# A change to a kernel

A Trainium2 kernel in Tile for eight cores. Each change is traced through the code before it is run; then its result is given, and at the end why.

## The inputs

From the reference program:

~~~python
kernel_name = 'mk_vit_tower_cls_d1_tok_img1024_r4_d35e48'
~~~

The reference program's inputs, by name, type and shape, before any split over the cores:

~~~text
x: bfloat16 [4, 512, 256, 4]
cls_tok: bfloat16 [1, 1, 256]
L0_tok_W0: bfloat16 [512, 256]
L0_tok_W1: bfloat16 [512, 256]
L0_tok_Wo: bfloat16 [256, 512]
L0_attn_Wq1: bfloat16 [256, 256]
L0_attn_Wq2: bfloat16 [256, 256]
L0_attn_Wk1: bfloat16 [256, 256]
L0_attn_Wk2: bfloat16 [256, 256]
L0_attn_Wv: bfloat16 [256, 512]
L0_attn_Wc: bfloat16 [512, 256]
L0_attn_lq1: bfloat16 [16, 16]
L0_attn_lk1: bfloat16 [16, 16]
L0_attn_lq2: bfloat16 [16, 16]
L0_attn_lk2: bfloat16 [16, 16]
L0_ffn_router_w: bfloat16 [64, 256]
L0_ffn_correction_bias: bfloat16 [64]
L0_ffn_up_w: bfloat16 [64, 256, 128]
L0_ffn_down_w: bfloat16 [64, 128, 256]
L0_ffn_shared_up_w: bfloat16 [256, 512]
L0_ffn_shared_down_w: bfloat16 [512, 256]
~~~

## The kernel

This version passes the check below. Parts that the changes do not touch are left out, as marked.

~~~python
import contextlib
import math
import ml_dtypes
import numpy as np
import concourse.bass as bass
import concourse.tile as tile
from concourse import mybir
BF = mybir.dt.bfloat16
F32 = mybir.dt.float32
ALU = mybir.AluOpType
ACTF = mybir.ActivationFunctionType
AX = mybir.AxisListType
LAMBDA_INIT = 0.8 - 0.6 * math.exp(-0.3 * (2 - 1))
LN_EPS = 1e-5
NEG = -1.0e30
BIGMASK = 3.0e38
SAFE = 40.0
BSCALE = 33.0
def input_shard_spec():
    return {"x": (("core_a", "core_b"), None, None, None)}
def _consts():
    ident = np.eye(128, dtype=np.float32)
# ... lines 23 to 36 left out
    mm = np.zeros((2, 128, 64), np.float32)
# ... lines 38 to 58 left out
def kernel(tc, ins, outs):
    nc = tc.nc
    PE, ACT, DVE, POOL, SP = nc.tensor, nc.scalar, nc.vector, nc.gpsimd, nc.sync
    out = outs[0]
    mm = PE.matmul
# ... lines 64 to 69 left out
    with contextlib.ExitStack() as es:
        wp = es.enter_context(tc.sbuf_pool(name="wp", bufs=1))
        ps = es.enter_context(tc.psum_pool(name="ps", bufs=1))
        dr = es.enter_context(tc.tile_pool(name="dr", bufs=1, space=bass.MemoryType.DRAM))
        def PS(dtype=F32):
            return ps.tile([128, 2, 512 if dtype == F32 else 1024], dtype, tag="s", bufs=2, name="pss")
        def P1(shape, dtype=F32, tag="p", name="psx"):
            return ps.tile(shape, dtype, tag=tag, bufs=2 if tag == "p" else 1, name=name + tag)
        def W(shape, dtype, name, tag=None):
            return wp.tile(shape, dtype, name=name, tag=tag or name, bufs=1)
        stt = W([128, st_np.shape[1]], BF, "stt")
        ptt = W([128, pt_np.shape[2]], BF, "ptt")
        rows = W([128, 129], F32, "rows")
        x_sb = W([128, 4, 1024], BF, "x_sb", "t8")
        xv = ins["x"][0].rearrange("(n two) d e -> two n (d e)", two=2)
        wall = W([128, 3, 1024], BF, "wall", "w8")
        w0 = wall[:, 0, :].rearrange("p (t d) -> p t d", t=4)
        w1 = wall[:, 1, :].rearrange("p (t d) -> p t d", t=4)
        wo = wall[:, 2, :].rearrange("p (t e) -> p t e", t=2)
        def xload(eng, H, o):
            p_ = par if o == 0 else 1 - par
            eng.dma_start(
                out=x_sb[:, 2 * H + o, :],
                in_=xv[bass.ds(p_, 1), 128 * H : 128 * H + 128, :].rearrange("o n f -> (o n) f"),
            )
# ... lines 95 to 125 left out
        SP.dma_start(out=cbias[:], in_=ins["L0_ffn_correction_bias"].rearrange("(o f) -> o f", o=1).broadcast_to([128, 64]))
        su = W([128, 2, 512], BF, "su")
        SP.dma_start(out=su[:], in_=ins["L0_ffn_shared_up_w"].rearrange("(p t) e -> p t e", t=2))
        sd = W([128, 4, 256], BF, "sd")
        SP.dma_start(out=sd[:], in_=ins["L0_ffn_shared_down_w"].rearrange("(t p) e -> p t e", p=128))
        wu = W([128, 64, 256], BF, "wu")
        wd = W([128, 64, 256], BF, "wd")
        uv = ins["L0_ffn_up_w"].rearrange("e (p t) i -> p e (t i)", t=2)
        dv = ins["L0_ffn_down_w"].rearrange("e i d -> i e d")
        for dst, v in ((wu, uv), (wd, dv)):
            for g in range(4):
                s = slice(16 * g, 16 * g + 16)
# ... lines 138 to 149 left out
        for _ in range(10):
            mm(out=pz[:], lhsT=wz[:, 0:128], rhs=wz[:], start=True, stop=True)
        wqp = W([128, 2, 8, 4, 32], BF, "wqp")
        wkp = W([128, 2, 8, 4, 32], BF, "wkp")
# ... lines 154 to 160 left out
        LI = 1.0 - LAMBDA_INIT
# ... lines 162 to 175 left out
        for a, pre in enumerate(("Wq", "Wk")):
            pgr = P1([128, 4, 128])
            for s_ in range(2):
                for hf in range(2):
                    for kt in range(2):
                        w_ = wn[pre + str(s_ + 1)][:, kt, 128 * hf : 128 * hf + 128]
                        mm(out=pgr[:, 2 * s_ + hf, :], lhsT=w_, rhs=w_, start=kt == 0, stop=kt == 1)
            for i in range(4):
                r_ = slice(32 * i, 32 * i + 32)
                DVE.tensor_reduce(out=grs[r_, a, :], in_=pgr[r_, :, r_], axis=AX.X, op=ALU.add, apply_absolute_value=True)
        grm = W([128, 2], BF, "grm")
        DVE.tensor_reduce(out=grm[:], in_=grs[:], axis=AX.X, op=ALU.max)
        pf = P1([1, 2, 128], BF, tag="m")
        for a in range(2):
            PE.transpose(out=pf[:, a, :], in_=grm[:, a : a + 1], identity=ident)
        fl = W([1, 2], F32, "fl")
        DVE.tensor_reduce(out=fl[:], in_=pf[:], axis=AX.X, op=ALU.max)
        fbb = W([1, 1], BF, "fbb")
        DVE.tensor_tensor(out=fbb[:], in0=fl[:, 0:1], in1=fl[:, 1:2], op=ALU.add)
        fli = W([1, 1], mybir.dt.int32, "fli")
        DVE.tensor_scalar(out=fli[:], in0=fbb[:], scalar1=SAFE / BSCALE, scalar2=None, op0=ALU.is_gt)
        pnb = P1([128, 1], tag="m")
        mm(out=pnb[:], lhsT=augr, rhs=fbb[:], start=True, stop=True)
        nb = W([128, 1], F32, "nb")
        DVE.tensor_copy(out=nb[:], in_=pnb[:])
        negm = W([128, 8, 256], BF, "negm")
        POOL.tensor_copy(out=negm[:].rearrange("p t c -> p (t c)"), in_=nb[:].broadcast_to([128, 2048]))
        wallt = W([128, 3, 2, 512], BF, "wallt")
        w0t, w1t, xt = (wallt[:, i] for i in range(3))
        wot = W([128, 4, 256], BF, "wot")
        def ecopy(eng, o, i):
            if eng is ACT:
                ACT.copy(out=o, in_=i)
            else:
                DVE.tensor_copy(out=o, in_=i)
        xs = x_sb[:].rearrange("p j (d e) -> p j d e", e=4)
        pwt = PS(BF)[:].rearrange("p a (k t f) -> p a k t f", k=2, t=4)
        for a, wsrc in enumerate((w0, w1)):
            for kt in range(2):
                for t in range(4):
                    PE.transpose(out=pwt[:, a, kt, t, :], in_=wsrc[:, t, kt * 128 : kt * 128 + 128], identity=ident)
        for a in range(2):
            ACT.copy(out=wallt[:, a], in_=pwt[:, a].rearrange("p k t f -> p k (t f)"))
        def at(H, n, k=0):
            return slice(n * H + k, n * H + k + n) if isinstance(H, int) else bass.ds(n * H + k, n)
        def xtr(H):
            pt = P1([128, 2, 2, 128], BF)
            for o in range(2):
                for kt in range(2):
                    PE.transpose(out=pt[:, kt, o, :], in_=xs[:, slice(2 * H + o, 2 * H + o + 1) if isinstance(H, int) else bass.ds(2 * H + o, 1), kt * 128 : kt * 128 + 128, 0].rearrange("p o c -> p (o c)"), identity=ident)
            DVE.tensor_copy(out=xt[:, :, at(H, 256)], in_=pt[:].rearrange("p k j f -> p k (j f)"))
        hid = W([128, 4, 512], BF, "hid")
        grelu = W([128, 4, 512], BF, "grelu")
        def mlp(H):
            c = at(H, 256)
            for e2 in range(2):
                es_ = slice(2 * e2, 2 * e2 + 2)
                pgu = PS()[:].rearrange("p a (e c) -> p a e c", e=2)
                pg, pu = pgu[:, 0], pgu[:, 1]
                for w_, p_ in ((w0t, pg), (w1t, pu)):
                    for u in range(2):
                        et = 2 * e2 + u
                        for kt in range(2):
                            i_ = mm(out=p_[:, u, :], lhsT=w_[:, kt, et * 128 : et * 128 + 128], rhs=xt[:, kt, c], start=kt == 0, stop=kt == 1)
                            if u == 0 and kt == 0 and isinstance(H, int):
                                tc.keep_in_program_order(i_)
                ACT.activation(out=grelu[:, es_, c], in_=pg, func=ACTF.Relu)
                DVE.tensor_tensor(out=hid[:, es_, c], in0=pu, in1=grelu[:, es_, c], op=ALU.mult)
        def wotr():
            pt = P1([128, 4, 2, 128], BF)
            for et in range(4):
                for dt in range(2):
                    PE.transpose(out=pt[:, et, dt, :], in_=wo[:, dt, et * 128 : et * 128 + 128], identity=ident)
            for k, eng in enumerate((ACT, DVE)):
                ecopy(eng, wot[:, 2 * k : 2 * k + 2], pt[:, 2 * k : 2 * k + 2].rearrange("p e d f -> p e (d f)"))
        def rstd_from_var(dst, var, n, scale=1.0, bias=None):
            ACT.activation(out=dst, in_=var, func=ACTF.Ln, scale=scale, bias=(bias if bias is not None else eps_t)[0:n, :])
            ACT.activation(out=dst, in_=dst, func=ACTF.Exp, scale=-0.5)
        mhalf = W([128, 4], F32, "mhalf")
        POOL.memset(mhalf[:], -0.5)
        def rstd_pool(dst, var, n, eps):
            POOL.tensor_scalar(out=dst, in0=var, scalar1=eps, scalar2=None, op0=ALU.add)
            w_ = dst.shape[1]
            POOL.tensor_tensor(out=dst, in0=dst, in1=mhalf[0:n, 0:w_] if len(dst.shape) == 2 else mhalf[0:n, 0:w_].unsqueeze(2), op=ALU.pow)
        hnt = W([128, 2, 512], BF, "hnt")
        def lnh_a(H, x_=""):
            st = []
            for o in range(2):
                bn = W([128, 6], F32, f"bn{x_ or H}{o}")
                mv = W([128, 2], F32, f"mv{x_ or H}{o}")
                ph = P1([128, 256])
                for et in range(4):
                    hc = slice(256 * H + 128 * o, 256 * H + 128 * o + 128) if isinstance(H, int) else bass.ds(256 * H + 128 * o, 128)
                    mm(out=ph[:], lhsT=hid[:, et, hc], rhs=wot[:, et, :], start=et == 0, stop=et == 3)
                DVE.bn_stats(out=bn[:], in_=ph[:])
                DVE.bn_aggr(out=mv[:], in_=bn[:])
                st.append((ph, mv))
            return st
        def lnh_r(H, st, x_=""):
            hn = wp.tile([128, 2, 256], BF, tag="hn", bufs=2, name="hnx")
            rss = [W([128, 1], F32, f"rs{x_ or H}{o}") for o in range(2)]
            nb_ = W([128, 1], F32, f"nbb{x_ or H}")
            for o in range(2):
                rstd_from_var(rss[o][:], st[o][1][:, 1:2], 128)
            (ph0, mv0), (ph1, mv1) = st
            DVE.tensor_scalar(out=hn[:, 0, :], in0=ph0[:], scalar1=mv0[:, 0:1], scalar2=rss[0][:], op0=ALU.subtract, op1=ALU.mult)
            DVE.scalar_tensor_tensor(out=nb_[:], in0=mv1[:, 0:1], scalar=-1.0, in1=rss[1][:], op0=ALU.mult, op1=ALU.mult)
            ACT.activation(out=hn[:, 1, :], in_=ph1[:], func=ACTF.Identity, scale=rss[1][:], bias=nb_[:])
            return hn
        def lnh_b(H, hn):
            ho = hnt[:, :, at(H, 256)].rearrange("p k (a o i) -> p k o a i", o=2, i=64)
            for o in range(2):
                pt = P1([128, 2, 128], BF)
                for kt in range(2):
                    PE.transpose(out=pt[:, kt, :], in_=hn[:, o, kt * 128 : kt * 128 + 128], identity=ident)
                ecopy((DVE, ACT)[o], ho[:, :, o], pt[:].rearrange("p k (a i) -> p k a i", i=64))
        def lnh(H, x_=""):
            lnh_b(H, lnh_r(H, lnh_a(H, x_), x_))
        q2 = W([128, 8, 256], BF, "q2")
        hnt_own = hnt[:].rearrange("p k (j c) -> p k j c", c=128)[:, :, :, 0:64]
        def qproj(H, t4s=(0, 1)):
            for t4 in t4s:
                pq = P1([128, 4, 128])
                for u in range(4):
                    for kt in range(2):
                        mm(
                            out=pq[:, u, :].rearrange("p (j c) -> p j c", c=64),
                            lhsT=wqp[:, kt, 4 * t4 + u, :, :].rearrange("p a b -> p (a b)"),
                            rhs=hnt_own[:, kt, 2 * H : 2 * H + 2, :],
                            start=kt == 0,
                            stop=kt == 1,
                        )
                ts_ = slice(4 * t4, 4 * t4 + 4)
                o = q2[:, ts_, 128 * H : 128 * H + 128]
                DVE.scalar_tensor_tensor(out=o, in0=pq, scalar=0.25, in1=negm[:, ts_, 128 * H : 128 * H + 128], op0=ALU.mult, op1=ALU.add)
        def kproj(H, *t2s):
            for t2 in t2s:
                pk = P1([128, 2, 256])
                for u in range(2):
                    for kt in range(2):
                        mm(
                            out=pk[:, u, :],
                            lhsT=wkp[:, kt, 2 * t2 + u, :, :].rearrange("p a b -> p (a b)"),
                            rhs=hnt[:, kt, 256 * H : 256 * H + 256],
                            start=kt == 0,
                            stop=kt == 1,
                        )
                o = kt_sb[:, 2 * t2 : 2 * t2 + 2, 256 * H : 256 * H + 256]
                if t2 % 2 == 0:
                    ACT.activation(out=o, in_=pk[:], func=ACTF.Identity, bias=rows[:, 0:1])
                else:
                    DVE.tensor_scalar(out=o, in0=pk[:], scalar1=rows[:, 0:1], scalar2=None, op0=ALU.add)
        bnc = W([1, 6], F32, "bnc")
        mvc = W([1, 2], F32, "mvc")
# ... lines 330 to 332 left out
        bdk = W([128, 8, 32], BF, "bdk")
        def clskey():
            tc.keep_in_program_order(DVE.bn_stats(out=bnc[:], in_=cls[:]))
            DVE.bn_aggr(out=mvc[:], in_=bnc[:])
            rstd_from_var(rsc[:], mvc[:, 1:2], 1)
            DVE.tensor_scalar(out=hnc[:], in0=cls[:], scalar1=mvc[:, 0:1], scalar2=rsc[:], op0=ALU.subtract, op1=ALU.mult)
        def clskey_b(x_=""):
            pt = P1([128, 2, 2], BF, tag="m")
            for kt in range(2):
                PE.transpose(out=pt[:, kt, 0:1], in_=hnc[:, kt * 128 : kt * 128 + 128], identity=ident[0:1, 0:1])
            DVE.tensor_copy(out=hnct[:], in_=pt[:, :, 0])
            pkc = P1([128, 8], tag="m")
            for t in range(8):
                for kt in range(2):
                    mm(out=pkc[:, t : t + 1], lhsT=wkp[:, kt, t, :, :].rearrange("p a b -> p (a b)"), rhs=hnct[:, kt : kt + 1], start=kt == 0, stop=kt == 1)
            kcs = W([128, 8], F32, "kcs" + x_)
            DVE.tensor_scalar(out=kcs[:], in0=pkc[:], scalar1=rows[:, 0:1], scalar2=None, op0=ALU.add)
            DVE.tensor_tensor(
                out=bdk[:],
                in0=kcs[:].unsqueeze(2).broadcast_to([128, 8, 32]),
                in1=bdm.rearrange("p (t c) -> p t c", c=32),
                op=ALU.mult,
            )
        xtr(0)
        pz2 = PS()[:, 0]
        for _ in range(3):
            tc.keep_in_program_order(mm(out=pz2, lhsT=wz[:, 0:128], rhs=wz[:], start=True, stop=True))
        unsafe = nc.values_load(fli[0:1, 0:1], min_val=0, max_val=1)
        with tc.If(unsafe > 0):
            wotr()
            with tc.For_i(0, 2) as Hr:
                xtr(Hr)
                mlp(Hr)
                lnh(Hr, "f")
            clskey()
            clskey_b("f")
            mx = W([128, 2, 32], F32, "mx")
            maug = W([128, 2, 8, 4, 32], BF, "maug", "kt8")
            POOL.memset(maug[:], 0.0)
            scs = W([128, 2, 32], F32, "scs")
            with tc.For_i(0, 8) as t:
# ... lines 374 to 382 left out
                kf = W([128, 512], BF, "kf", "xf")
                DVE.tensor_scalar(out=qf[:], in0=pq[:], scalar1=0.25, scalar2=None, op0=ALU.mult)
                ACT.copy(out=kf[:], in_=pk[:])
                for H in range(2):
                    psc = P1([128, 4], tag="m")
                    mm(out=psc[:], lhsT=qf[:, H * 128 : H * 128 + 128], rhs=bdk[:, bass.ds(t, 1), bass.ds(4 * t, 4)].rearrange("p o c -> p (o c)"), start=True, stop=True)
                    DVE.tensor_copy(out=scs[:, H, bass.ds(4 * t, 4)], in_=psc[:])
                    nk = 256 * (H + 1)
                    for i in range(4):
                        p1 = P1([128, nk])
                        r_ = slice(32 * i, 32 * i + 32)
                        mm(out=p1[:], lhsT=qf[r_, H * 128 : H * 128 + 128], rhs=kf[r_, 0:nk], start=True, stop=False)
                        mm(out=p1[:, nk - 256 : nk], lhsT=ident, rhs=mask1, start=False, stop=True)
                        DVE.tensor_reduce(out=mx[:, H, bass.ds(4 * t + i, 1)], in_=p1[:], axis=AX.X, op=ALU.max)
            for H in range(2):
                DVE.tensor_tensor(out=mx[:, H, :], in0=mx[:, H, :], in1=scs[:, H, :], op=ALU.max)
                DVE.tensor_scalar(
                    out=maug[:, H, :, :, 16:17], in0=mx[:, H, :].rearrange("p (t i o) -> p t i o", i=4, o=1), scalar1=-1.0, scalar2=None, op0=ALU.mult
                )
            for t in range(8):
# ... lines 403 to 406 left out
        kt_sb = W([128, 8, 512], BF, "kt_sb", "kt8")
        mlp(0)
        wotr()
        xtr(1)
        rwt = W([128, 2, 64], BF, "rwt")
        def rwtr():
            ptw = P1([128, 2, 64], BF, tag="m")
            for kt in range(2):
                PE.transpose(out=ptw[:, kt, :], in_=rw[:, kt::2], identity=ident[0:64, 0:64])
            DVE.tensor_copy(out=rwt[:], in_=ptw[:])
        def psum_pool(dst, src, w, name):
            while w > 1:
                w //= 2
                o = dst if w == 1 else W([128, 2, 16, w], F32, f"{name}{w}", {16: "yt", 8: "h2"}.get(w, f"hs{w}"))[:]
                tc.keep_in_program_order(POOL.tensor_tensor(out=o, in0=src[:, :, :, 0:w], in1=src[:, :, :, w : 2 * w], op=ALU.add))
                src = o
        wv = W([128, 2, 512], BF, "wv")
        wvm = W([128, 2, 16], F32, "wvm")
        def vproj(H):
            pv = PS()
            for k in range(2):
                j = 2 * H + k
                for kt in range(2):
                    mm(out=pv[:, k, :], lhsT=hnt[:, kt, j * 128 : j * 128 + 128], rhs=wv[:, kt, :], start=kt == 0, stop=kt == 1)
            ACT.copy(out=va[:, 2 * H : 2 * H + 2, :, 0:32], in_=pv[:].rearrange("p k (h c) -> p k h c", c=32))
        lp = W([128, 2, 256], F32, "lp")
        ls = W([128, 2, 16], F32, "ls")
        le = W([128, 2, 16], F32, "le")
        nlam = W([128, 16], F32, "nlam")
        def lam():
            tc.keep_in_program_order(ACT.activation(out=le[:], in_=ls[:], func=ACTF.Exp))
            DVE.scalar_tensor_tensor(out=nlam[:], in0=le[:, 1, :], scalar=-LAMBDA_INIT, in1=le[:, 0, :], op0=ALU.add, op1=ALU.subtract)
        def clsval():
            pvc = P1([32, 512], tag="m")
            for kt in range(2):
                mm(out=pvc[:], lhsT=hnct[:, kt : kt + 1].broadcast_to([128, 32]), rhs=wv[:, kt, :], start=kt == 0, stop=kt == 1)
            vcs = W([32, 512], F32, "vcs", "wvn")
            ACT.copy(out=vcs[:], in_=pvc[:])
            for s in range(2):
                e_s = eye32.rearrange("p (h s) -> p h s", s=2)[:, :, s : s + 1]
                POOL.tensor_tensor(
                    out=bdv[0:32, :, s, 0:32],
                    in0=vcs[:].rearrange("p (h c) -> p h c", c=32),
                    in1=e_s.broadcast_to([32, 16, 32]),
                    op=ALU.mult,
                )
                POOL.tensor_copy(out=bdv[0:32, :, s, 32:33], in_=e_s)
        pT1s = [W([128, 2, 4, 512], BF, f"pTb{i}", tg) for i, tg in enumerate(("t8", "w8"))]
        for i in range(2):
            DVE.memset(pT1s[i][:, :, :, 0:64], 0.0)
# ... lines 457 to 459 left out
        pa = P1([128, 2, 256], tag="a")
        def clsscores(H):
            psc = P1([32, 128], tag="m")
            for t in range(8):
                mm(out=psc[:], lhsT=bdk[:, t, :], rhs=q2[:, t, 128 * H : 128 * H + 128], start=t == 0, stop=t == 7)
            ACT.activation(out=pct[0:32, 128 * H : 128 * H + 128], in_=psc[:], func=ACTF.Exp)
        def resid(H):
            for et in range(4):
                mm(
                    out=pa[:, H, :], lhsT=hid[:, et, H * 256 : H * 256 + 128], rhs=wot[:, et, :], start=(H == 0 and et == 0), stop=False, skip_group_check=True
                )
        def HT(n):
            H, tt = divmod(n, 4)
            return H, tt, (pT0s if H == 0 else pT1s)[tt % 2], 2 * H + 1
        def unit(n, k):
            H, tt, pT, nb_ = HT(n)
            nc_ = 64 + 128 * nb_
            s_ = PS()
            pr = k % 2
            us = (0, 1) if H == 0 else (k // 2,)
            off = 0
            for u in us:
                t = 2 * tt + u
                for j in (nb_,) + tuple(range(nb_)):
                    w_ = 64 if j == nb_ else 128
                    for e in range(2):
                        r_ = slice(32 * (2 * pr + e), 32 * (2 * pr + e) + 32)
                        mm(
                            out=s_[:, e, off : off + w_],
                            lhsT=kt_sb[r_, t, 128 * j : 128 * j + 128],
                            rhs=q2[r_, t, 128 * H + 128 - w_ : 128 * H + 128],
                            start=True,
                            stop=True,
                        )
                    off += w_
            if H == 0:
                ACT.activation(out=pT[:, 2 * pr : 2 * pr + 2, :, 64:256], in_=s_[:, :, 0 : 2 * nc_].rearrange("p s (t c) -> p s t c", t=2), func=ACTF.Exp)
            else:
                ACT.activation(out=pT[:, us[0], 2 * pr : 2 * pr + 2, 64:512], in_=s_[:, :, 0:nc_], func=ACTF.Exp)
        def mask(n, k, eng):
            H, tt, pT, nb_ = HT(n)
            if H == 0:
                dg = pT[:, 2 * k : 2 * k + 2].rearrange("p i t (g c) -> p (i t) g c", c=64)[:, :, 1:3, :]
            else:
                dg = pT[:, k].rearrange("p i (g c) -> p i g c", c=64)[:, :, 1::5, :]
            eng.tensor_tensor(out=dg, in0=dg, in1=mask01.unsqueeze(1).unsqueeze(1).broadcast_to([128, 4, 2, 64]), op=ALU.min)
        ST = [dict() for _ in range(8)]
        def pv(n):
            H, tt, pT, nb_ = HT(n)
            c = slice(128 * H, 128 * H + 128)
            ng = nb_ + 1
            py = P1([128, 2, 4, 33])
            ST[n]["py"] = py
            for u in range(2):
                t = 2 * tt + u
                mm(
                    out=py[:, u].rearrange("p s c -> p (s c)"), lhsT=pct[:, c], rhs=bdv_f[:, t * 132 : t * 132 + 132], start=u == 0, stop=False, skip_group_check=True
                )
            for u in range(2):
                for g in range(ng):
                    for i in range(4):
                        mm(
                            out=py[:, u, i, :],
                            lhsT=(pT[:, i, u] if H == 0 else pT[:, u, i])[:, 128 * ((g + 1) % ng) : 128 * ((g + 1) % ng) + 128],
                            rhs=va[:, g, 4 * tt + 2 * u + i // 2, :],
                            start=False,
                            stop=g == ng - 1,
                            skip_group_check=True,
                        )
        def comb(n):
            H, tt, pT, nb_ = HT(n)
            pyv = ST[n]["py"][:].rearrange("p t s c -> p (t s) c")
            rec = wp.tile([128, 8], F32, tag="rec", bufs=2, name="rec")
            DVE.reciprocal(out=rec[:], in_=pyv[:, :, 32])
            recv = rec[:].rearrange("p (h s) -> p h s", s=2)
            DVE.tensor_tensor(out=recv[:, :, 1], in0=recv[:, :, 1], in1=nlam[:, 4 * tt : 4 * tt + 4], op=ALU.mult)
            yn = wp.tile([128, 8, 32], F32, tag="yn", bufs=2, name="yn")
            DVE.tensor_tensor(out=yn[:], in0=pyv[:, :, 0:32], in1=rec[:].unsqueeze(2).broadcast_to([128, 8, 32]), op=ALU.mult)
            ynv = yn[:].rearrange("p (h s) c -> p h s c", s=2)
            y = wp.tile([128, 4, 32], F32, tag="ycur", bufs=3, name="ycur")
            DVE.tensor_tensor(out=y[:], in0=ynv[:, :, 0, :], in1=ynv[:, :, 1, :], op=ALU.add)
            sq = wp.tile([128, 4, 32], F32, tag="sq", bufs=2, name="sq")
            (DVE if n == 7 else POOL).tensor_tensor(out=sq[:], in0=y[:], in1=y[:], op=ALU.mult)
            ST[n]["y"], ST[n]["sq"] = y, sq
        def ssr(n):
            ss = wp.tile([128, 4], F32, tag="ss", bufs=3, name="ss")
            DVE.tensor_reduce(out=ss[:], in_=ST[n]["sq"][:], axis=AX.X, op=ALU.add)
            ST[n]["ss"] = ss
        def ybf(n):
            ss, y = ST[n]["ss"], ST[n]["y"]
            rstd_from_var(ss[:], ss[:], 128, bias=epsh)
            yb = wp.tile([128, 4, 32], BF, tag="yb", bufs=3, name="yb")
            DVE.scalar_tensor_tensor(
                out=yb[:], in0=y[:], scalar=LI * math.sqrt(32.0), in1=ss[:].unsqueeze(2).broadcast_to([128, 4, 32]), op0=ALU.mult, op1=ALU.mult
            )
            ST[n]["yb"] = yb
        def trp(n):
            H, tt, pT, nb_ = HT(n)
            ptr = P1([128, 128], BF, tag="m")
            PE.transpose(out=ptr[:], in_=ST[n]["yb"][:].rearrange("p h c -> p (h c)"), identity=ident)
            DVE.tensor_copy(out=yt[:, tt, 128 * H : 128 * H + 128], in_=ptr[:])
        def wcm(n):
            H, tt, pT, nb_ = HT(n)
            mm(out=pa[:, H, :], lhsT=yt[:, tt, 128 * H : 128 * H + 128], rhs=wc[:, tt, :], start=False, stop=tt == 3, skip_group_check=True)
        cq = {}
        def clsq_a():
            pvt = P1([128, 4], tag="m")
            for ct in range(4):
                for kt in range(2):
                    mm(out=pvt[:, ct : ct + 1], lhsT=wv[:, kt, 128 * ct : 128 * ct + 128], rhs=hnct[:, kt : kt + 1], start=kt == 0, stop=kt == 1)
            nlt = W([128, 4, 4], F32, "nlt")
            DVE.tensor_tensor(
                out=nlt[:], in0=nlam[:].rearrange("p (a b) -> p a b", b=4), in1=hsel.unsqueeze(1).broadcast_to([128, 4, 4]), op=ALU.mult
            )
            ol = W([128, 4], F32, "ol")
            DVE.tensor_reduce(out=ol[:], in_=nlt[:], axis=AX.X, op=ALU.add)
            ycl = W([128, 4], F32, "ycl")
            DVE.scalar_tensor_tensor(out=ycl[:], in0=ol[:], scalar=1.0, in1=pvt[:], op0=ALU.add, op1=ALU.mult)
            sqc = W([128, 4], F32, "sqc")
            DVE.tensor_tensor(out=sqc[:], in0=ycl[:], in1=ycl[:], op=ALU.mult)
            cq["y"], cq["sq"] = ycl, sqc
        def clsq_b():
            ycl, sqc = cq["y"], cq["sq"]
            pvr = P1([128, 4], tag="m")
            mm(out=pvr[:], lhsT=ones32, rhs=sqc[:], start=True, stop=True)
            ssc = W([128, 4], F32, "ssc")
            rstd_from_var(ssc[:], pvr[:], 128)
            DVE.scalar_tensor_tensor(out=yt[:, :, 256:257], in0=ycl[:].unsqueeze(2), scalar=LI, in1=ssc[:].unsqueeze(2), op0=ALU.mult, op1=ALU.mult)
        def clsq_c():
            pc = P1([1, 256], tag="m")
            for ct in range(4):
                mm(out=pc[:], lhsT=yt[:, ct, 256:257], rhs=wc[:, ct, :], start=ct == 0, stop=ct == 3)
            DVE.tensor_tensor(out=h2[0:1, 2, :], in0=pc[:], in1=cls[:], op=ALU.add)
            ln2_a(2)
        NTS = (129, 128)
        xf = W([128, 3, 256], BF, "xf")
        xfts = [W([128, 2, 130], BF, f"xft{H}") for H in range(2)]
        def ln2_a(q):
            n = 128 if q < 2 else 1
            src = pa[:, q, :] if q < 2 else h2[0:1, 2, :]
            bn2 = W([128, 6], F32, f"bn2{q}")
            mv2 = W([128, 2], F32, f"mv2{q}")
            rs2 = W([128, 1], F32, f"rs2{q}")
            DVE.bn_stats(out=bn2[0:n, :], in_=src)
            DVE.bn_aggr(out=mv2[0:n, :], in_=bn2[0:n, :])
            rstd_from_var(rs2[0:n, :], mv2[0:n, 1:2], n)
            DVE.tensor_scalar(out=xf[0:n, q, :], in0=src, scalar1=mv2[0:n, 0:1], scalar2=rs2[0:n, :], op0=ALU.subtract, op1=ALU.mult)
        def ln2_b(H):
            pt = P1([128, 2, 130], BF, tag="m")
            for kt in range(2):
                PE.transpose(out=pt[:, kt, 0:128], in_=xf[:, H, kt::2], identity=ident)
                if H == 0:
                    PE.transpose(out=pt[:, kt, 128:129], in_=xf[0:1, 2, kt::2], identity=ident[0:1, 0:1])
            DVE.tensor_copy(out=xfts[H][:, :, 0 : NTS[H]], in_=pt[:, :, 0 : NTS[H]])
            ACT.copy(out=h2[:, H, :], in_=pa[:, H, :])
        BIG = -3.0e38
        cbss = [None, None]
        def route(H):
            nq = 2 - H
            xft = xfts[H]
            def lvl(shape, name, dtype=F32):
                return W(shape, dtype, f"{name}_{H}", "rt_" + name)
            ns = [128, 1][:nq]
            ee = lvl([128, nq, 64], "ee")
            pl = P1([128, 2, 64], tag="m")
            for q in range(nq):
                for kt in range(2):
                    l = xft[:, kt, 0:128] if q == 0 else xft[:, kt, 128:129].broadcast_to([128, 128])
                    mm(out=pl[:, q, :], lhsT=l, rhs=rwt[:, kt, :], start=kt == 0, stop=kt == 1)
            sc = lvl([128, nq, 64], "sc")
            ACT.activation(out=ee[:], in_=pl[:, 0:nq, :], func=ACTF.Exp, scale=-1.0)
            ACT.activation(out=ee[:], in_=ee[:], func=ACTF.Ln, bias=1.0)
            ACT.activation(out=sc[:], in_=ee[:], func=ACTF.Exp, scale=-1.0)
            sfc = lvl([128, nq, 64], "sfc")
            DVE.tensor_tensor(out=sfc[:], in0=sc[:], in1=cbias[:].unsqueeze(1).broadcast_to([128, nq, 64]), op=ALU.add)
            yield
            sv = sfc[:].rearrange("p q (g e) -> p (q g) e", e=8)
            G = 8 * nq
            hi, lo = lvl([128, G, 4], "hi1"), lvl([128, G, 4], "lo1")
            DVE.tensor_tensor(out=hi[:], in0=sv[:, :, 0:4], in1=sv[:, :, 4:8], op=ALU.max)
            DVE.tensor_tensor(out=lo[:], in0=sv[:, :, 0:4], in1=sv[:, :, 4:8], op=ALU.min)
            w = 4
            while w > 1:
                w //= 2
                nh, x2, l2, nl = (lvl([128, G, w], f"{a}{w}") for a in ("nh", "x2", "l2", "nl"))
                DVE.tensor_tensor(out=nh[:], in0=hi[:, :, 0:w], in1=hi[:, :, w : 2 * w], op=ALU.max)
                DVE.tensor_tensor(out=x2[:], in0=hi[:, :, 0:w], in1=hi[:, :, w : 2 * w], op=ALU.min)
                DVE.tensor_tensor(out=l2[:], in0=lo[:, :, 0:w], in1=lo[:, :, w : 2 * w], op=ALU.max)
                DVE.tensor_tensor(out=nl[:], in0=x2[:], in1=l2[:], op=ALU.max)
                hi, lo = nh, nl
            gs = lvl([128, nq, 8], "gs")
# ... lines 651 to 656 left out
            for q in range(nq):
                DVE.max(out=g8[:, q, :], in_=gs[:, q, :])
            DVE.memset(g8[:, :, 4:8], BIG)
            for q in range(nq):
                DVE.match_replace(out=g8r[:, q, :], in_to_replace=g8[:, q, :], in_values=gs[:, q, :], imm_value=-2.0e38)
            DVE.tensor_tensor(out=gm[:], in0=g8r[:], in1=gs[:], op=ALU.not_equal)
            DVE.tensor_tensor(
                out=msk[:].rearrange("p q (g e) -> p q g e", e=8),
                in0=sfc[:].rearrange("p q (g e) -> p q g e", e=8),
                in1=gm[:].unsqueeze(3).broadcast_to([128, nq, 8, 8]),
                op=ALU.mult,
            )
            yield
            for q in range(nq):
                DVE.max(out=m8[:, q, :], in_=msk[:, q, :])
                DVE.match_replace(out=mr[:, q, :], in_to_replace=m8[:, q, :], in_values=msk[:, q, :], imm_value=-2.0e38)
            DVE.tensor_tensor(out=sel[:], in0=mr[:], in1=msk[:], op=ALU.not_equal)
            DVE.tensor_tensor(out=cw[:], in0=sel[:], in1=sc[:], op=ALU.mult)
            DVE.tensor_reduce(out=den[:, 0:nq], in_=cw[:], axis=AX.X, op=ALU.add)
            DVE.tensor_scalar(out=den[:, 0:nq], in0=den[:, 0:nq], scalar1=1e-20, scalar2=1.0 / 2.5, op0=ALU.add, op1=ALU.mult)
            DVE.reciprocal(out=den[:, 0:nq], in_=den[:, 0:nq])
            DVE.tensor_tensor(out=cbf[:], in0=cw[:], in1=den[:, 0:nq].unsqueeze(2).broadcast_to([128, nq, 64]), op=ALU.mult)
            ct_ps = P1([64, 130], BF, tag="m")
            for q in range(nq):
                n = ns[q]
                PE.transpose(out=ct_ps[:, q * 128 : q * 128 + n], in_=cbf[0:n, q, :], identity=ident[0:n, 0:n])
            ctb = lvl([64, 130], "ctb", BF)
            NT = NTS[H]
            DVE.tensor_copy(out=ctb[:, 0:NT], in_=ct_ps[:, 0:NT])
            cdr = dr.tile([64, NT], BF, name=f"cdr{H}")
            SP.dma_start(out=cdr[:], in_=ctb[:, 0:NT])
            cbs = []
            for g in range(4):
                cbg = wp.tile([128, 16, NT], BF, tag=("grelu", "wqp", "negm", "wkp")[g], bufs=1, name=f"cbg{H}")
                SP.dma_start(
                    out=cbg[:].rearrange("p e t -> p (e t)"),
                    in_=cdr[16 * g : 16 * g + 16, :].rearrange("e t -> (e t)").rearrange("(o f) -> o f", o=1).broadcast_to([128, 16 * NT]),
                )
                cbs.append(cbg)
            cbss[H] = cbs
        psum_pool(wvm[:].unsqueeze(3), wvn[:].rearrange("p t (h c) -> p t h c", c=32), 32, "wvs")
        POOL.tensor_scalar(out=wvm[:], in0=wvm[:], scalar1=1.0 / 32, scalar2=None, op0=ALU.mult)
        for kt in range(2):
            POOL.tensor_tensor(
                out=wv[:, kt, :].rearrange("p (h c) -> p h c", c=32),
                in0=wvn[:, kt, :].rearrange("p (h c) -> p h c", c=32),
                in1=wvm[:, kt, :].unsqueeze(2).broadcast_to([128, 16, 32]),
                op=ALU.subtract,
            )
        POOL.tensor_tensor(out=lp[:, 0, :], in0=lam_in[:, 0, :], in1=lam_in[:, 1, :], op=ALU.mult)
        POOL.tensor_tensor(out=lp[:, 1, :], in0=lam_in[:, 2, :], in1=lam_in[:, 3, :], op=ALU.mult)
        def rplace(H, places):
            m = []
            for tg, n in places:
                t_ = W([128, n, 130 - 2 * H], BF, f"r{H}{tg}", tg)
                m += [(t_, k) for k in range(n)]
            return m
        rmap = [None, None]
        rmap[0] = rplace(0, (("pTa0", 12), ("pTa1", 12), ("t8", 24), ("w8", 20)))
        rmap[1] = rplace(1, (("qbd", 56), ("wallt", 12)))
        GU = (3, 4)
        def ups(H, g):
            NT = NTS[H]
            w_ = GU[H]
            e0 = 2 * w_ * g
            pu = PS()
            n = min(2 * w_, 68 - e0)
            for u in range(n):
                e = e0 + u
                for kt in range(2):
                    l = su[:, kt, e * 128 : e * 128 + 128] if e < 4 else wu[:, e - 4, kt * 128 : kt * 128 + 128]
                    c_ = NT * (u % w_)
                    mm(out=pu[:, u // w_, c_ : c_ + NT], lhsT=l, rhs=xfts[H][:, kt, 0:NT], start=kt == 0, stop=kt == 1)
            t_, k = rmap[H][e0]
            if n == 2 * w_:
                o = t_[:, k : k + n, 0:NT].rearrange("p (a u) c -> p a u c", a=2)
                ACT.activation(out=o, in_=pu[:, :, 0 : w_ * NT].rearrange("p a (u c) -> p a u c", c=NT), func=ACTF.Relu)
            else:
                assert n <= w_
                ACT.activation(out=t_[:, k : k + n, 0:NT], in_=pu[:, 0, 0 : n * NT].rearrange("p (u c) -> p u c", c=NT), func=ACTF.Relu)
        psum_pool(ls[:].unsqueeze(3), lp[:].rearrange("p s (h c) -> p s h c", c=16), 16, "lps")
        clskey()
        st0 = lnh_a(0)
        hn0 = lnh_r(0, st0)
        mlp(1)
        clskey_b()
        lnh_b(0, hn0)
        rwtr()
        ET = mybir.EngineType
        if True:
            qproj(0, (0,))
            kproj(0, 0, 1)
            unit(0, 0)
            qproj(0, (1,))
            st1 = lnh_a(1)
            lam()
            unit(0, 1)
            clsval()
            unit(1, 0)
            mask(0, 0, DVE)
            hn1 = lnh_r(1, st1)
            vproj(0)
            clsscores(0)
            mask(0, 1, DVE)
            unit(1, 1)
            lnh_b(1, hn1)
            kproj(0, 2)
            pv(0)
            mask(1, 0, DVE)
            kproj(0, 3)
            comb(0)
            mask(1, 1, DVE)
            clsq_a()
            qproj(1, (0,))
            ssr(0)
            for n in (2, 3):
                unit(n, 0)
                pv(n - 1)
                unit(n, 1)
                mask(n, 0, DVE)
                comb(n - 1)
                ybf(n - 2)
                mask(n, 1, DVE)
                kproj(1, n - 2)
                ssr(n - 1)
                trp(n - 2)
                if n == 2:
                    clsq_b()
                    resid(0)
                    qproj(1, (1,))
                else:
                    clsscores(1)
                    vproj(1)
                wcm(n - 2)
            unit(4, 0)
            for n in (4, 5, 6, 7):
                unit(n, 1)
                if n > 4:
                    mask(n - 1, 1, DVE)
                pv(n - 1)
                ybf(n - 2)
                unit(n, 2)
                trp(n - 2)
                comb(n - 1)
                mask(n, 0, DVE)
                wcm(n - 2)
                unit(n, 3)
                ssr(n - 1)
                if n == 4:
                    resid(1)
                    clsq_c()
                    kproj(1, 2, 3)
                elif n == 5:
                    ln2_a(0)
                elif n == 6:
                    ln2_b(0)
                    for _ in route(0):
                        pass
                if n < 7:
                    unit(n + 1, 0)
            mask(7, 1, DVE)
            pv(7)
            ybf(6)
            comb(7)
            trp(6)
            ups(0, 0)
            ssr(7)
            ybf(7)
            wcm(6)
            ups(0, 1)
            trp(7)
            ups(0, 2)
            wcm(7)
            ln2_a(1)
            ups(0, 3)
            ups(0, 4)
            ln2_b(1)
        pos = [P1([128, 2, 130], tag="p", name="po") for _ in range(2)]
        def downs(H, g, cbs):
            NT = NTS[H]
            t_, k_ = rmap[H][4 * g]
            r = t_[:, k_ : k_ + 4, 0:NT]
            hh = wp.tile([128, 4, 130], BF, tag="hh", bufs=4, name="hh")
            if g == 0:
                DVE.tensor_tensor(out=hh[:, :, 0:NT], in0=r, in1=r, op=ALU.mult)
            else:
                k = 4 * g - 4
                tt = wp.tile([128, 4, 130], BF, tag="tt", bufs=2, name="tt")
                DVE.tensor_tensor(out=tt[:, :, 0:NT], in0=r, in1=cbs[k // 16][:, k % 16 : k % 16 + 4, :], op=ALU.mult)
                DVE.tensor_tensor(out=hh[:, :, 0:NT], in0=tt[:, :, 0:NT], in1=r, op=ALU.mult)
            for u in range(4):
                e = 4 * g + u
                for dt in range(2):
                    l = sd[:, e, dt * 128 : dt * 128 + 128] if g == 0 else wd[:, e - 4, dt * 128 : dt * 128 + 128]
                    mm(out=pos[H][:, dt, 0:NT], lhsT=l, rhs=hh[:, u, 0:NT], start=(e == 0 and dt == 0), stop=e == 67, skip_group_check=True)
        every = W([128, 2, 8, 256], BF, "every", "kt8")
        ov = out[:, 1:513, :].rearrange("b (q p r) d -> q r p b d", q=2, r=2)
        def tail(H):
            NT = NTS[H]
            ot = W([128, 2, 130], BF, f"ot{H}")
            ACT.copy(out=ot[:, :, 0:NT], in_=pos[H][:, :, 0:NT])
            fin = W([128, 256], BF, f"fin{H}")
            pt = P1([128, 2, 128], BF, tag="m")
            for dt in range(2):
                PE.transpose(out=pt[:, dt, :], in_=ot[:, dt, 0:128], identity=ident)
            DVE.tensor_tensor(out=fin[:], in0=pt[:].rearrange("p d f -> p (d f)"), in1=h2[:, H, :], op=ALU.add)
            with tc.collective(replica_groups=[list(range(8))], shared_outs=[every[:, H]], sems=1) as cc:
                (recv,) = cc.sems
                cc.remote_dma_broadcast_einops(every[:, H], fin[:], remote_sem=recv, repeat="R p f -> S p R f")
                cc.wait_inc(recv, 16, acquire=[every[:, H]])
            ev = every[:, H].rearrange("p (b r) d -> r p b d", r=2)
            for r in range(2):
                (SP, ACT)[r].dma_start(out=ov[H, r], in_=ev[r])
            if H == 0:
                finc = W([1, 256], BF, "finc")
                ptc = P1([1, 2, 128], BF, tag="m")
                for dt in range(2):
                    PE.transpose(out=ptc[:, dt, :], in_=ot[:, dt, 128:129], identity=ident)
                DVE.tensor_tensor(out=finc[:], in0=ptc[:].rearrange("p d f -> p (d f)"), in1=h2[0:1, 2, :], op=ALU.add)
                SP.dma_start(out=out[:, 0, :], in_=finc[:].unsqueeze(1).broadcast_to([1, 4, 256]))
        cb0 = cbss[0]
        for _ in route(1):
            pass
        cb1 = cbss[1]
        for g in range(5, 12):
            ups(0, g)
        for g in range(5):
            downs(0, g, cb0)
        for g in range(9):
            ups(1, g)
            for k in (5 + 2 * g, 6 + 2 * g):
                if k < 17:
                    downs(0, k, cb0)
        tail(0)
        for g in range(17):
            downs(1, g, cb1)
        tail(1)
~~~

## The check

Each version is built for the chip and then run in the instruction-level simulator with its race detector on. The run must end, and the outputs must be finite and agree with the reference within bounds. A version can fail by a data race, a semaphore race, a deadlock, NaN or inf, wrong values, a read of memory that it has not written, or a refusal by the build. The simulator fills memory that was never written with NaN and refuses most reads of bytes that still belong to an earlier tile. Tile gives a tile its slot at its first write; tiles of one tag take their slots in the order in which the code first writes them, while other ready work may be reordered; a deadlock over slots is found when the kernel is built. The race detector takes semaphore waits and drains, with what follows from them, as order. Queue order serves between TensorE's matmuls and transposes, except in the row-tile case below; on another engine it does not order a compute instruction's write after an earlier compute instruction's read, whatever the distance. It also counts as data races, when nothing orders them, two engines on one PSUM bank and 32-partition quadrant, reads included; two matmuls from different row tiles of one tiling mode into one bank and quadrant; and two Pool instructions in which different Q7 cores both read or both write the same 16 partitions, the cores being counted from each operand's start partition. A wait on an engine's compute instruction covers its earlier compute instructions. Most reads of SBUF or PSUM bytes last written under another tensor's name are refused, padding included.

## Change 1, to the kernel above

~~~diff
--- before.py
+++ after.py
@@ -715,18 +715,26 @@
         rmap[0] = rplace(0, (("pTa0", 12), ("pTa1", 12), ("t8", 24), ("w8", 20)))
         rmap[1] = rplace(1, (("qbd", 56), ("wallt", 12)))
         GU = (3, 4)
-        def ups(H, g):
-            NT = NTS[H]
-            w_ = GU[H]
-            e0 = 2 * w_ * g
+        def ups_mm(H, out, e):
+            for kt in range(2):
+                l = su[:, kt, e * 128 : e * 128 + 128] if e < 4 else wu[:, e - 4, kt * 128 : kt * 128 + 128]
+                mm(out=out, lhsT=l, rhs=xfts[H][:, kt, 0 : NTS[H]], start=kt == 0, stop=kt == 1)
+        def ups1(H, e0):
+            NT, w_ = NTS[H], GU[H]
+            pu = P1([128, 512])
+            for u in range(w_):
+                ups_mm(H, pu[:, NT * u : NT * u + NT], e0 + u)
+            t_, k = rmap[H][e0]
+            DVE.tensor_scalar(
+                out=t_[:, k : k + w_, 0:NT], in0=pu[:, 0 : w_ * NT].rearrange("p (u c) -> p u c", c=NT), scalar1=0.0, scalar2=None, op0=ALU.max
+            )
+        def ups(H, e0):
+            NT, w_ = NTS[H], GU[H]
             pu = PS()
             n = min(2 * w_, 68 - e0)
             for u in range(n):
-                e = e0 + u
-                for kt in range(2):
-                    l = su[:, kt, e * 128 : e * 128 + 128] if e < 4 else wu[:, e - 4, kt * 128 : kt * 128 + 128]
-                    c_ = NT * (u % w_)
-                    mm(out=pu[:, u // w_, c_ : c_ + NT], lhsT=l, rhs=xfts[H][:, kt, 0:NT], start=kt == 0, stop=kt == 1)
+                c_ = NT * (u % w_)
+                ups_mm(H, pu[:, u // w_, c_ : c_ + NT], e0 + u)
             t_, k = rmap[H][e0]
             if n == 2 * w_:
                 o = t_[:, k : k + n, 0:NT].rearrange("p (a u) c -> p a u c", a=2)
@@ -794,42 +802,49 @@
                 if n > 4:
                     mask(n - 1, 1, DVE)
                 pv(n - 1)
-                ybf(n - 2)
+                if n != 5:
+                    ybf(n - 2)
                 unit(n, 2)
-                trp(n - 2)
+                if n != 5:
+                    trp(n - 2)
                 comb(n - 1)
                 mask(n, 0, DVE)
-                wcm(n - 2)
+                if n != 5:
+                    wcm(n - 2)
                 unit(n, 3)
                 ssr(n - 1)
                 if n == 4:
-                    resid(1)
+                    ybf(3)
                     clsq_c()
                     kproj(1, 2, 3)
+                    trp(3)
+                    resid(1)
+                    wcm(3)
+                    ln2_a(0)
                 elif n == 5:
-                    ln2_a(0)
-                elif n == 6:
                     ln2_b(0)
                     for _ in route(0):
                         pass
                 if n < 7:
                     unit(n + 1, 0)
+                if n > 5:
+                    for k in range(4):
+                        ups1(0, 12 * (n - 6) + 3 * k)
             mask(7, 1, DVE)
             pv(7)
             ybf(6)
             comb(7)
             trp(6)
-            ups(0, 0)
+            ups(0, 24)
             ssr(7)
             ybf(7)
             wcm(6)
-            ups(0, 1)
+            ups(0, 30)
             trp(7)
-            ups(0, 2)
+            ups(0, 36)
             wcm(7)
             ln2_a(1)
-            ups(0, 3)
-            ups(0, 4)
+            ups(0, 42)
             ln2_b(1)
         pos = [P1([128, 2, 130], tag="p", name="po") for _ in range(2)]
         def downs(H, g, cbs):
@@ -878,12 +893,12 @@
         for _ in route(1):
             pass
         cb1 = cbss[1]
-        for g in range(5, 12):
-            ups(0, g)
+        for e in range(48, 68, 6):
+            ups(0, e)
         for g in range(5):
             downs(0, g, cb0)
         for g in range(9):
-            ups(1, g)
+            ups(1, 8 * g)
             for k in (5 + 2 * g, 6 + 2 * g):
                 if k < 17:
                     downs(0, k, cb0)
~~~

### Trace

1. The hunks, in order.
   - `ups_mm(H, out, e)` holds the two-step matmul of one expert.
   - `ups1(H, e0)` takes a PSUM tile of tag `p` ([128, 512] F32), computes three experts for H=0, and applies ReLU on DVE into `rmap[H][e0]`.
   - `ups` now takes the first expert index instead of a group number.
   - In the n=4..7 loop `ybf(3)`, `trp(3)`, `wcm(3)` move from n=5 into n=4. `resid(1)` moves behind `clsq_c` and `kproj`. `ln2_a(0)` moves from n=5 to n=4, and `ln2_b(0)` with `route(0)` from n=6 to n=5.
   - Four `ups1` calls are added at n=6 and four at n=7. The tail calls become `ups(0, 24/30/36/42)`.
   - The later loops become `range(48, 68, 6)` and `ups(1, 8 * g)`.

2. Is every expert computed once, into the place that `downs` reads?
   - n=6 gives `12 * 0 + 3 * k` = 0, 3, 6, 9, and n=7 gives 12, 15, 18, 21. Then come 24, 30, 36, 42, and then 48, 54, 60, 66.
   - `rmap[0]` is `pTa0` for 0..11, `pTa1` for 12..23, `t8` for 24..47 and `w8` for 48..67.
   - e0=9 writes k=9..11, the end of `pTa0`. e0=12 is k=0 of `pTa1`, and e0=21 ends at 23.
   - e0=42 writes t8 slots 18..23. e0=66 has n = min(6, 2) = 2, so `assert n <= w_` holds and slots 18..19 of `w8` are written.
   - For H=1, 8*g runs over 0, 8, ..., 64. e0=48 fills qbd slots 48..55, 56 is wallt slot 0, and 64 has n=4, slots 8..11. The old formula `2 * w_ * g` gave the same numbers.
   - `downs(0, 2)` reads slots 8..11, written by the calls at 6 and 9. The coverage is complete and no write crosses a tile.

3. Are the matmuls of `ups1` sound in PSUM?
   - NT=129, so the three outputs are columns 0..128, 129..257 and 258..386. That is 1548 bytes, inside one 2 KiB bank.
   - Each expert runs kt=0 with start and kt=1 with stop before the next begins. The Trainium skill's PSUM page says `first_mm` clears bits over the bank but not data, so finished columns survive the next start.
   - The DVE read is `pu[:, 0 : w_ * NT]`, that is 0..386, exactly what was written. Columns 387..511 are never read.

4. Is the DVE ReLU legal and equal?
   - `tensor_scalar` has one PSUM input, F32, an immediate 0.0 with `ALU.max`, and a BF output in SBUF. Shapes are [128, 3, 129] on both sides.
   - It is elementwise and no accumulation is involved. max(x, 0) is what `ACTF.Relu` gave, rounded to the same dtype.

5. Does the extra use of tag `p` (two slots) tangle with tiles held open?
   - At n=6, `pv(5)` takes a slot and `comb(5)` reads it through `ST[n]["py"]`, both before the `ups1` calls. At n=7, `pv(6)` and `comb(6)` likewise precede them.
   - Four `ups1` tiles rotate over the two slots, each released by its own DVE read. `pv(7)` then takes the next slot and `comb(7)` reads it.
   - `pos` takes both slots only from `downs(0, 0)` and `downs(1, 0)`, after every `ups1`. `route(1)` and `tail` use tag `m`, and `ups` uses `s`.
   - No `p` tile waits for a reader that itself waits for a later `p` tile, so no slot cycle arises.

6. Are the destination slots free when `ups1` writes early?
   - HT gives `pT0s[tt % 2]` for H=0, so units 0..3 use those. Their last reader is `pv(3)`, emitted at n=4 before any `ups1`.
   - That `pT0s` holds the tags `pTa0` and `pTa1` is in a left-out line. The safety does not hang on the guess: a tile of these tags still in use would hold its slot by its accessors, and the printed H=1 buffers are `t8` and `w8`, not these.
   - DVE earlier wrote masks there in place. The PE reads of `pv` follow those masks, and the new DVE write waits for the PE readers through the release, so the write is ordered by semaphores rather than by queue order.
   - `downs` reading on DVE what DVE wrote is a read-after-write, which Tile tracks and waits on.
   - `t8` is `pT1s[0]`, last read by `pv(6)`. `ups(0, 24)` is emitted after `pv(7)`. `w8` is `pT1s[1]`, last read by `pv(7)`, and e0=48 comes later still.

7. Does the moved unit-3 chain see its inputs?
   - At n=4 the order is `pv(3)`, `ybf(2)`, `trp(2)`, `comb(3)`, `wcm(2)`, `ssr(3)`, then `ybf(3)`, `clsq_c`, `kproj(1, 2, 3)`, `trp(3)`, `resid(1)`, `wcm(3)`, `ln2_a(0)`.
   - `ST[3]["ss"]` is set by `ssr(3)`, `ST[3]["yb"]` by `ybf(3)`, and `yt[:, 3, 0:128]` by `trp(3)`.
   - `if n != 5` drops index 3 there and only there. n=6 handles 4, n=7 handles 5, and the tail handles 6 and 7.
   - Tag `m` goes trp(2), pc, trp(3), each read by DVE before the next, so one slot suffices. `yb`, `ss` and `ycur` have three slots and unit 3 now releases its own sooner.

8. Does accumulation in `pa` survive the new order?
   - The only start is in `resid(0)` at n=2, et=0. It clears the bits of the bank, columns of H=1 included.
   - `resid(1)` at n=4 has start False, so its first matmul overwrites where bits are clear and the next three add. `wcm(4)` adds to it at n=6.
   - `wcm(3)` ends H=0 with stop, after wcm(0), wcm(1), wcm(2) and `resid(0)`. Columns are disjoint, so its order against `resid(1)` is free.
   - `ln2_a(0)` comes after `wcm(3)`, so its statistics see all five terms.
   - Could DVE or ACT read this bank while PE writes H=1? The reads are of the same tile, and Tile's bank tracking serializes two engines on one bank within a tensor. That covers `ACT.copy(out=h2[:, H, :], in_=pa[:, H, :])` beside the DVE reads too.

9. Does `ln2_b(0)` at n=5 find the class token? It transposes `xf[0:1, 2, kt::2]`, written by `ln2_a(2)` inside `clsq_c` at n=4, and `xf[:, 0]`, written by `ln2_a(0)` at n=4. `xfts[0]` columns 0..128 are then full, and `ups1` at n=6 reads 0..128.

10. Does `route(0)` at n=5 steal live buffers?
    - Its broadcasts take tags `grelu`, `wqp`, `negm`, `wkp`.
    - The last readers are `mlp(1)` for grelu, `qproj(1, (1,))` at n=2 for wqp and negm, and `kproj(1, 2, 3)` at n=4 for wkp. All are emitted earlier.
    - Parts of `route` are left out, but they are unchanged. `cb0` is still read by `downs(0, ...)` and `route(1)` still follows, so the relation between cb0 and cb1 is untouched.

11. Weighing: the riskiest new access is the DVE ReLU write into `pTa0`/`pTa1` while attention is still running. `pv(3)` at n=4 is the last reader there, and H=1 uses `t8` and `w8`. The second is the early read of `pa`, closed by `wcm(3)` standing before `ln2_a(0)`. No fault was found, so the forecast is a pass. The remaining doubt is the left-out `pT0s` and `route` lines.

Verdict before the run: it passes the check (chance of passing: 91 in 100).

### Result

The version passed the check.

## Why change 1 passed

A near version deadlocked:

~~~text
concourse.bass_interp.DeadlockException: Deadlock detected!
Tile every_2862 (needed by I-3344, InstRemoteDMABroadcastHostgenTriggerAnt from kernel.py::1010) is waiting for a slot of tag 'kt8' of pool 'wp' (bufs=1); all of that tag's slots are held by kt_sb_521.
Tile r0pTa0_592 (needed by I-1476, InstTensorScalarPtr from kernel.py::728) is waiting for a slot of tag 'pTa0' of pool 'wp' (bufs=1); all of that tag's slots are held by pTa0_198.
Tile psxp_1485 (needed by I-1486, InstMatmult from kernel.py::721) is waiting for a slot of tag 'p' of pool 'ps' (bufs=2); all of that tag's slots are held by psxp_1469, psxp_1477.
[cut]
~~~

From that version to this one (the hunks that bear on the fault; one other is left out):

~~~diff
--- before.py
+++ after.py
@@ -846,137 +847,4 @@
             ups(0, 42)
             ln2_b(1)
-        def rplace(H, places):
-            m = []
-            for tg, n in places:
-                t_ = W([128, n, 130 - 2 * H], BF, f"r{H}{tg}", tg)
-                m += [(t_, k) for k in range(n)]
-            return m
-        rmap = [None, None]
-        rmap[0] = rplace(0, (("pTa0", 12), ("pTa1", 12), ("t8", 24), ("w8", 20)))
-        rmap[1] = rplace(1, (("qbd", 56), ("wallt", 12)))
-        GU = (3, 4)
-        def ups_mm(H, out, e):
-            for kt in range(2):
-                l = su[:, kt, e * 128 : e * 128 + 128] if e < 4 else wu[:, e - 4, kt * 128 : kt * 128 + 128]
-                mm(out=out, lhsT=l, rhs=xfts[H][:, kt, 0 : NTS[H]], start=kt == 0, stop=kt == 1)
-        def ups1(H, e0):
-            NT, w_ = NTS[H], GU[H]
-            pu = P1([128, 512])
-            for u in range(w_):
-                ups_mm(H, pu[:, NT * u : NT * u + NT], e0 + u)
-            t_, k = rmap[H][e0]
-            DVE.tensor_scalar(
-                out=t_[:, k : k + w_, 0:NT], in0=pu[:, 0 : w_ * NT].rearrange("p (u c) -> p u c", c=NT), scalar1=0.0, scalar2=None, op0=ALU.max
-            )
-        def ups(H, e0):
-            NT, w_ = NTS[H], GU[H]
-            pu = PS()
-            n = min(2 * w_, 68 - e0)
-            for u in range(n):
-                c_ = NT * (u % w_)
-                ups_mm(H, pu[:, u // w_, c_ : c_ + NT], e0 + u)
-            t_, k = rmap[H][e0]
-            if n == 2 * w_:
-                o = t_[:, k : k + n, 0:NT].rearrange("p (a u) c -> p a u c", a=2)
-                ACT.activation(out=o, in_=pu[:, :, 0 : w_ * NT].rearrange("p a (u c) -> p a u c", c=NT), func=ACTF.Relu)
-            else:
-                assert n <= w_
-                ACT.activation(out=t_[:, k : k + n, 0:NT], in_=pu[:, 0, 0 : n * NT].rearrange("p (u c) -> p u c", c=NT), func=ACTF.Relu)
-        clskey()
-        st0 = lnh_a(0)
-        hn0 = lnh_r(0, st0)
-        mlp(1)
-        clskey_b()
-        lnh_b(0, hn0)
-        rwtr()
-        ET = mybir.EngineType
-        if True:
-            qproj(0, (0,))
-            kproj(0, 0, 1)
-            unit(0, 0)
-            qproj(0, (1,))
-            st1 = lnh_a(1)
-            lam()
-            unit(0, 1)
-            clsval()
-            unit(1, 0)
-            mask(0, 0, DVE)
-            hn1 = lnh_r(1, st1)
-            vproj(0)
-            clsscores(0)
-            mask(0, 1, DVE)
-            unit(1, 1)
-            lnh_b(1, hn1)
-            kproj(0, 2)
-            pv(0)
-            mask(1, 0, DVE)
-            kproj(0, 3)
-            comb(0)
-            mask(1, 1, DVE)
-            clsq_a()
-            qproj(1, (0,))
-            ssr(0)
-            for n in (2, 3):
-                unit(n, 0)
-                pv(n - 1)
-                unit(n, 1)
-                mask(n, 0, DVE)
-                comb(n - 1)
-                ybf(n - 2)
-                mask(n, 1, DVE)
-                kproj(1, n - 2)
-                ssr(n - 1)
-                trp(n - 2)
-                if n == 2:
-                    clsq_b()
-                    resid(0)
-                    qproj(1, (1,))
-                else:
-                    clsscores(1)
-                    vproj(1)
-                wcm(n - 2)
-            unit(4, 0)
-            for n in (4, 5, 6, 7):
-                unit(n, 1)
-                if n > 4:
-                    mask(n - 1, 1, DVE)
-                pv(n - 1)
-                ybf(n - 2)
-                unit(n, 2)
-                trp(n - 2)
-                comb(n - 1)
-                mask(n, 0, DVE)
-                wcm(n - 2)
-                unit(n, 3)
-                ssr(n - 1)
-                if n == 4:
-                    resid(1)
-                    clsq_c()
-                    kproj(1, 2, 3)
-                elif n == 5:
-                    ln2_a(0)
-                elif n == 6:
-                    ln2_b(0)
-                    for _ in route(0):
-                        pass
-                if n < 7:
-                    unit(n + 1, 0)
-            mask(7, 1, DVE)
-            pv(7)
-            ybf(6)
-            comb(7)
-            trp(6)
-            ups(0, 0)
-            ssr(7)
-            ybf(7)
-            wcm(6)
-            ups(0, 1)
-            trp(7)
-            ups(0, 2)
-            wcm(7)
-            ln2_a(1)
-            ups(0, 3)
-            ups(0, 4)
-            ln2_b(1)
         pos = [P1([128, 2, 130], tag="p", name="po") for _ in range(2)]
         def downs(H, g, cbs):
~~~

The riskiest place is the early ReLU of `ups1`, which first writes the `rmap[0]` tile of tag `pTa0` while attention is still running. That tag has one slot (`bufs=1` in `W`). The slot is free only because all `pT0s` work belongs to units 0 to 3, whose last reader, `pv(3)`, is called at n=4; `ups1` starts at n=6.

In the near version the removed hunk repeats the whole block from `clskey()` to the last `ln2_b(1)` after the edited one. `unit(0, 0)`, `mask(0, 0, DVE)` and `pv(0)` therefore access the old tile again, so `pTa0_198` cannot be released. The message shows the chain: I-1476, the `InstTensorScalarPtr` of `ups1`, needs `r0pTa0_592`. It reads one PSUM tile. By the numbering (a tile, six matmuls, the ReLU) that tile is `psxp_1469`, and `psxp_1477` belongs to the second `ups1` call, whose ReLU writes the same `r0pTa0_592`. The two fill tag `p`, so I-1486, the first matmul of the third call, cannot have `psxp_1485`. The repeated block's `p` tiles, for example those of `qproj` and `pv`, come later in that tag's order, so the accesses that would release `pTa0_198` never run. `kt_sb_521` is likewise held by the repeated `kproj` and `unit` calls, so `every_2862` is a consequence.

The deciding rule, slots taken in code order at first write, is the check's; the message names the holders. Here the block stands once, so no access to `pT0s` follows `ups1`.

On a chip. No chip run of this version is shown, and a pass in the simulator leaves that open.

The trace in hindsight. The forecast was right. Step 6 decided it, with `pv(3)` at n=4 as the last reader before `ups1` at n=6; step 5 closed the `p` rotation. One sentence in step 6 is false: "The safety does not hang on the guess". A slot still held by later accessors keeps the data safe but can end in deadlock, as `r0pTa0_592` against `pTa0_198` shows; the pass needs `pT0s` to have no use after `ups1` that itself waits behind `ups1`, and here it has none at all. That `pT0s` carries `pTa0` and `pTa1` rested on a left-out line; the message shows a `pTa0_198` holding that tag. The other counts hold on recount: 1548 bytes, experts 0 to 67, slots 18..19 of `w8`. The pass settles the doubt about `route` under the simulator.

To carry over. When a tile of a one-slot tag is first written earlier than before, find every access to the tag's previous tile and check whether any comes later in the code; if one does and needs a slot of a tag that the blocked new work has filled, the build deadlocks.
